# A change to a kernel

A Trainium2 kernel in raw Bass. Each change is traced through the code before it is run; then its result is given, and at the end why.

## The inputs

From the reference program:

~~~python
kernel_name = 'mk_xattn_ffn_d1_seqx_r4_b8bc81'
~~~

The reference program's inputs, by name, type and shape:

~~~text
x: float32 [8, 112, 1024]
ctx_4096: float32 [8, 375, 1024]
L0_xattn_Wq: float32 [1024, 4096]
L0_xattn_Wk: float32 [1024, 512]
L0_xattn_Wv: float32 [1024, 512]
L0_xattn_Wo: float32 [4096, 1024]
L0_ffn_gate_w: float32 [1024, 8]
L0_ffn_up_w: float32 [1024, 2048]
L0_ffn_down_w: float32 [2048, 1024]
L0_ffn_fc1_w: float32 [1024, 512]
L0_ffn_fc2_w: float32 [512, 1024]
L0_ffn_expert_w: float32 [512, 512]
L0_ffn_ln_gamma: float32 [1024]
L0_ffn_ln_beta: float32 [1024]
~~~

## The kernel

This version passes the check below. Parts that the changes do not touch are left out, as marked.

~~~python
from contextlib import ExitStack
import concourse.bass as bass
from concourse import mybir
F32 = mybir.dt.float32
F32R = mybir.dt.float32r
ALU = mybir.AluOpType
ACT = mybir.ActivationFunctionType
AX = mybir.AxisListType
P = 128
B, SQ, HID = 8, 112, 1024
SC = 375
NH, NKV, D = 32, 4, 128
G = NH // NKV
INT, LAT, NE = 2048, 512, 8
KEYS = SC + SQ
KP = 488
# ... lines 17 to 20 left out
ROWS = B * SQ
RT = ROWS // P
PARTS = ((0, 4 * P), (4 * P, ROWS))
HALF = ROWS // 2
NK = HID // P
# ... lines 26 to 28 left out
SLAB = NK * P
# ... lines 30 to 35 left out
P_WO = 0
N_WO_SLABS = 14
P_SEG2 = P_WO + (NKV - 1) * N_WO_SLABS
P_FC1 = P_SEG2 + NK
P_EXP = P_FC1 + LAT // P
P_FC2 = P_EXP + LAT // P // 2
P_FFN = P_FC2 + 4
N_POS = P_FFN
F_PAIRS = INT // (2 * P)
F_BLOCKS = ("A11", "S2", "A12", "S3", "S1", "A22", "S4")
F_TILES = {2: (0, 0), 4: (1, 1), 5: (1, 0), 6: (0, 1)}
# ... lines 47 to 52 left out
W_SUMS = ("T1", "T4", "T3", "T2")
# ... lines 54 to 57 left out
    return [min(max(r * P - b * SQ, 0), SQ) for r in (3, 6)]
def slab_ended(a):
    return PAIR_AT[a // 2] + 1 if a % 2 == 0 else PAIR_AT[a // 2 + 1]
# ... lines 61 to 67 stand in the diff
    paired = [[at[0, 0], at[1, 0], at[0, 1], at[1, 1]]] + [[at[r, 0], at[r, 1]] for r in range(2, RT)]
    return single, paired
def both(what, r):
    return [(what, r, 0), (what, r, 1)]
# ... lines 72 to 80 left out
N_COMB = 7
LAST_QUAD = {3: (0, 1, 2), 4: (3, 4), 5: (5, 6)}
WO_SINGLE, WO_PAIRED = row_products("wo", P_SEG2)
SEG2 = WO_SINGLE + [g for j, tiles in enumerate(WO_PAIRED) for g in tiles + both("n", j)] + weave(
# ... lines 85 to 92 stand in the diff
    return {j: sorted(p for p in last if last[p] == j) for j in last.values()}
C_LAT = N_CTX * B
C_VL = C_LAT + 2 * NKV
# ... lines 96 to 102 stand in the diff
    for g in segment:
        out.append(out[-1] + (g[0] in WITH_HI))
    return out
H_SEG2 = hi_before(SEG2, C_WO)
def xattn_ffn(nc, x, ctxT, slabs, wkv, gate, gamma, beta, out):
    with ExitStack() as top:
        def sb(name, cols, dt=F32):
            return top.enter_context(nc.sbuf_tensor(name, [P, cols], dt))
        def sem(name):
            return top.enter_context(nc.semaphore(name))
        def sems(name, n):
            return [sem(f"{name}{j}") for j in range(n)]
        def dram(name, shape):
            return nc.dram_tensor(name, shape, F32).ap()
# ... lines 117 to 119 left out
        kl_d = dram("k_latents_scratch", (NKV, P, 2, ROWS))
        v_d = dram("v_scratch", (NKV, B, P, 8 * D))
        t_d = dram("output_weight_sums_scratch", (NKV - 1, 4, 2, P, 4, 2 * P))
        x2_d = dram("x2_beta_scratch", (ROWS, HID))
        with nc.sbuf_tensor("act_region", [P, 2 * 2 * NK * KP], F32R) as RA:
            pass
        RA_RAW = sb("act_region_unrounded", 2 * 2 * NK * KP)
# ... lines 127 to 135 stand in the diff
        RAW = sb("slab_raw", 2 * SLAB)
        with nc.sbuf_tensor("tile_region_rounded", [P, 4268], F32R) as FB_R:
            pass
        FB = sb("tile_region", 4268)
        YR = sb("y_region", B * HID)
        ident = sb("ident", P)
        gate_raw = sb("gate_raw", NK * NE)
        small = sb("small", 240)
        def part(t, at, n):
            return t[:, at:at + n]
        def f32(ap):
            return ap.bitcast(F32)
# ... lines 148 to 168 left out
        T_WORDS = 4 * HALF
# ... lines 170 to 177 left out
        X2_ALL = [part(RB, l * NK * ROWS, NK * ROWS).rearrange("p (k n) -> p k n", k=NK) for l in range(2)]
        X2 = [[t[:, :, first:end] for t in X2_ALL] for first, end in PARTS]
        def x2_block(kh, h):
            return [t[:, 4 * kh:4 * kh + 4, h * HALF:(h + 1) * HALF] for t in X2_ALL]
        F_WORDS = 4 * HALF
        F11, F21, F12, F22 = x2_block(0, 0), x2_block(1, 0), x2_block(0, 1), x2_block(1, 1)
        F_T2, F_T3, F_T4 = [[part(RA, (2 * i + l) * F_WORDS, F_WORDS).rearrange("p (k n) -> p k n", k=4) for l in range(2)]
                            for i in range(3)]
        F_ROWS = {"A11": F11, "S2": F_T2, "A12": F21, "S3": F_T3, "S1": F12, "A22": F_T4, "S4": F22}
        F_OUT = {"T2": F_T2, "T3": F_T3, "T1": F12, "T4": F_T4}
# ... lines 188 to 198 stand in the diff
        def s_block(i):
            return [part(RB, S_AT + (2 * i + l) * ROW_BLOCK, ROW_BLOCK).rearrange("p (k n) -> p k n", k=4) for l in range(2)]
        S1, S2, S3 = [s_block(i) for i in range(3)]
        S4 = A21
        S_END = S_AT + 6 * ROW_BLOCK
        assert S_END + SLAB <= SLOT_AT[0] + 2 * QC + 2 * KP
        ROW_OPERAND = {"A11": A11, "A12": A12, "A22": A22, "S1": S1, "S2": S2, "S3": S3, "S4": S4}
        WS = [[part(RC, (2 * s + l) * SLAB, SLAB) for l in range(2)] for s in range(2)]
        WS += [[part(RD, l * SLAB, SLAB) for l in range(2)], [part(RB, 2 * NK * ROWS + l * SLAB, SLAB) for l in range(2)]]
        WW = WS[0:3] + [[part(RB, S_END, SLAB), part(RA, 2 * NK * ROWS, SLAB)]]
# ... lines 209 to 217 left out
        T2, T3, T4 = [t_block(RB, i * 2 * T_WORDS) for i in range(3)]
        T1 = B12
# ... lines 220 to 245 left out
        Y = part(YR, 0, RT * HID).rearrange("p (r e) -> p r e", r=RT)
# ... lines 247 to 254 left out
        rw = small[:, 72:72 + RT]
        lg = small[:, 80:80 + RT * NE]
        top8 = small[:, 144:144 + RT * NE]
        bank = [top.enter_context(nc.psum_tensor(f"bank{j}", [P, 512], F32)) for j in range(8)]
        GB = [bank[7], bank[3], bank[4], bank[5]]
        SB, AV = bank[0:3], bank[5:7]
        order = [GB[j] for j in range(4)]
        LAST_USE = [j for j in range(4) if order[j] is not bank[5]]
        TB = [order[j] for j in LAST_USE]
        LAST_USE.append([j for j in range(4) if order[j] is bank[5]][0])
        RING = [0, 1, 2, 0, 1, 2, 0]
        FREED_BY = [0, 0, 0, 1, 2, 3, 4]
        UNIT_BANKS, LN_BANK = bank[0:7], bank[7]
# ... lines 268 to 281 stand in the diff
        s_sst = sems("weight_sums_stored", 2)
        s_wr = sems("weight_block_loaded", 7)
        s_sum = sems("weight_sums", 2)
# ... lines 285 to 324 left out
        s_mm = sem("group_done")
        s_hi = sem("hi_of_group")
        s_ev = sem("group_taken")
        s_up = sem("up_product_done")
        s_first_p = sem("first_up_product_copied")
        s_upc = sem("up_products_combined")
        s_sq = sem("hidden_block_squared")
        s_hhi = sem("hi_of_hidden_block")
        s_hlo = sem("lo_of_hidden_block")
        s_ur = {name: sem(f"up_block_{name}_loaded") for name in ("A11", "A12", "A21", "A22")}
        s_usum = sem("up_block_sums")
# ... lines 336 to 341 stand in the diff
        s_fthi = sem("hi_of_row_block_sum")
        s_ftlo = sem("lo_of_row_block_sum")
        s_relu = sem("relu_done")
# ... lines 345 to 405 left out
        def _(sp):
            def row_slab(first, kp, eh):
                return slabs[first + 4 * eh:first + 4 * eh + 4, :, 2 * P * kp:2 * P * (kp + 1)].rearrange("m p c -> p m c")
# ... lines 409 to 413 left out
            def slab_no(p):
                return T_WO + (NKV - 1) * NK + p - P_SEG2
            def fc2_slab(a):
                kp, eh = FC2_SLABS[a]
                at = 512 * eh + 2 * P * kp
                return slabs[slab_no(P_FC2):slab_no(P_FFN), :, at:at + 2 * P].rearrange("m p c -> p m c")
            def next_slab(p):
# ... lines 421 to 427 left out
                if p < P_SEG2 + NK:
                    sp.dma_start(rows, row_slab(slab_no(P_SEG2), *ROW_SLABS[p - P_SEG2])).then_inc(s_raw[p % 2], 16)
                    return
                if P_FC2 <= p < P_FFN:
                    sp.dma_start(RAWS[p % 2].rearrange("p (m c) -> p m c", m=4),
                                 fc2_slab(p - P_FC2)).then_inc(s_raw[p % 2], 16)
# ... lines 434 to 557 left out
            def load_y(j):
                r = Y_ORDER[j]
                sp.dma_start(Y[:, r, :], x[r * P:(r + 1) * P, :]).then_inc(s_y[j // 2], 16)
# ... lines 561 to 571 left out
            for n in range(1, NKV * B - 1):
# ... lines 573 to 578 left out
                if j == 0 and kv > 0:
                    sp.wait_ge(s_mm, C_WO + N_WO * (kv - 1) + PAIR_AT[6])
                load_qk((n + 1) // B, (n + 1) % B, n + 1, (n + 1) % 2)
                first = 1 if kv == 0 else 0
# ... lines 583 to 602 left out
                if sums and j == B - 1:
# ... lines 604 to 607 left out
                    if kv < NKV - 2:
                        sp.wait_ge(s_mm, C_WO + N_WO * kv + PAIR_AT[6])
# ... lines 610 to 618 left out
            for j, g in enumerate(SEG2):
                for p in ended.get(j, []):
                    next_slab(p + 6)
                if g[0] == "n" and g[2] == 1:
                    r = g[1]
                    sp.wait_ge(s_x2b, r + 1)
                    sp.dma_start(x2_d[r * P:(r + 1) * P, :], Y[:, r, :]).then_inc(s_x2st, 16)
            def load_x2(r):
                sp.dma_start(XB[r % 3], x2_d[r * P:(r + 1) * P, :]).then_inc(s_xin[r % 3], 16)
            def ffn_slab(j):
                return slabs[slab_no(P_FFN) + j]
            def load_up(p, name):
                m = 2 * p + int(name[1]) - 1
# ... lines 632 to 641 stand in the diff
            for p in range(F_PAIRS):
                more = p + 1 < F_PAIRS
# ... lines 644 to 650 stand in the diff
                        sp.wait_ge(s_ulo, 7 * p + n + 1)
                        load_up(p + 1, name)
# ... lines 653 to 659 stand in the diff
            for r in range(3):
                load_x2(r)
            for r in range(RT - 1):
                sp.wait_ge(s_o, r + 1)
                sp.dma_start(out[r * P:(r + 1) * P, :], Y[:, r, :]).then_inc(s_out, 16)
                if r + 3 < RT:
                    load_x2(r + 3)
            for eh in range(2):
                sp.wait_ge(s_oh, eh + 1)
                sp.dma_start(out[(RT - 1) * P:RT * P, cols_of(eh)], Y[:, RT - 1, cols_of(eh)]).then_inc(s_out, 16)
            sp.wait_ge(s_out, 16 * (RT + 1))
        @block.gpsimd
        def _(pool):
            pool.memset(f32(RD[:, 0:HALF]), 0.0).then_inc(s_warm, 1)
# ... lines 674 to 677 left out
            for n, (free, count) in enumerate([*((q, FREE) for q in (*s_qst, *s_kst, s_vst, s_comb, s_qlo)), (s_avl, 2)]):
                pool.memset(small[:, 212 + n:213 + n], 0.0).then_inc(free, count)
            def slab_lo(p, s, raw):
                pool.wait_ge(s_whi, p + 1)
                pool.tensor_tensor(WS[s][1], RAWS[raw], f32(WS[s][0]), ALU.subtract).then_inc(s_wlo, 1)
            def next_lo(p):
                if p < N_POS:
                    slab_lo(p, slot_of(p), p % 2)
# ... lines 686 to 691 left out
            pool.memset(f32(part(RC, 0, 6 * NKV * D)), 0.0).then_inc(s_pad, 1)
# ... lines 693 to 721 left out
            pool.wait_ge(s_mm, N_UNITS)
# ... lines 723 to 730 left out
            def p_normalise(n, first=0, end=QT):
                for i in range(first, end):
                    pool.wait_ge(s_rec, QT * n + i + 1)
                    pool.tensor_tensor(PR[i][:, 0:KEYS], PR[i][:, 0:KEYS], rrow[:, i:i + 1].broadcast_to([P, KEYS]),
                                       ALU.mult).then_inc(s_pn, 1)
# ... lines 736 to 753 left out
            def basis(i, eh, op):
                r = i if eh else 3 + i
                pool.tensor_tensor(Y[:, r, cols_of(eh)], Y[:, r, cols_of(eh)], Y[:, 3 + i, cols_of(1)], op).then_inc(s_basis, 1)
# ... lines 757 to 782 left out
            pool.wait_ge(s_mm, C_SEG2)
            pool.memset(f32(part(RA, 2 * NK * ROWS, NK * P)), 0.0).then_inc(s_gz, 1)
            pool.wait_ge(s_ev, C_SEG2)
            for i in range(1, B - 1):
                p_normalise((NKV - 1) * B + i + 1)
                basis((i - 1) // 2, (i - 1) % 2, ALU.add)
            for a in range(1, 4):
                next_lo(P_SEG2 + a)
            pool.wait_ge(s_misc, 32)
# ... lines 792 to 798 stand in the diff
                    pool.tensor_tensor(Y[:, r, :], Y[:, r, :], BETA, ALU.add).then_inc(s_x2b, 1)
            def up_sum(step, p, out, a, b, op):
                if step == 1:
# ... lines 802 to 806 left out
            def up_lo(p, n):
                u = 7 * p + n
                pool.wait_ge(s_uhi, u + 1)
                pool.tensor_tensor(F_UNIT[u % 2][1], F_BLOCK[F_SRC[F_BLOCKS[n]]], f32(F_UNIT[u % 2][0]), ALU.subtract).then_inc(s_ulo, 1)
                if n in (0, 2):
# ... lines 812 to 838 stand in the diff
                pool.tensor_tensor(Y[:, r, :], Y[:, r, :], GAMMA, ALU.mult).then_inc(s_gm, 1)
                pool.wait_ge(s_gm, r + 1)
                pool.wait_ge(s_xin[r % 3], 16 * (r // 3 + 1))
                pool.tensor_tensor(Y[:, r, :], Y[:, r, :], XB[r % 3], ALU.add).then_inc(s_o, 1)
        @block.scalar
        def _(act):
            def slab_hi(p, s, raw, c):
                act.wait_ge(s_raw[raw], 8 * p + 16 - 8 * raw)
                act.wait_ge(s_mm, c)
                act.activation(WS[s][0], RAWS[raw], ACT.Copy).then_inc(s_whi, 1)
            def next_hi(p, c):
                if p < N_POS:
                    slab_hi(p, slot_of(p), p % 2, c)
            def hi(c, dst, src, scale=1.0):
                act.wait_ge(s_mm, c + 1)
                act.activation(dst, src, ACT.Copy, scale=scale).then_inc(s_hi, 1)
# ... lines 855 to 860 left out
            def piece_hi(k):
                act.wait_ge(s_piece[k % 3], 16 * (k // 3 + (k % 3 > 0)))
                act.activation(piece(k, 0), PRAW[k % 3], ACT.Copy).then_inc(s_phi, 1)
            for s in range(2):
                act.wait_ge(s_half[s], 16)
                act.activation(part(RB, 512 * s, 512), PRAW[0][:, 512 * s:512 * s + 512], ACT.Copy).then_inc(s_phi, 1)
                act.wait_ge(s_fhalf[s], 16)
                act.activation(HT[0][:, 0, s, 0:SC], CRAW[:, s, :], ACT.Copy).then_inc(s_fhi, 1)
            for k in range(1, 4):
                piece_hi(k)
                act.wait_ge(s_first[k], 16)
                act.activation(HT[0][:, 0, 2 * k:2 * k + 2, 0:SC], CRAW[:, 2 * k:2 * k + 2, :], ACT.Copy).then_inc(s_fhi, 1)
            for k in range(4, NK):
                piece_hi(k)
            def ctx_hi(b, j, freed):
                act.wait_ge(s_ctx, 16 * b)
                if freed is not None:
                    act.wait_ge(s_mm, freed)
                act.activation(HT[j][:, 0, :, 0:SC], CRAW, ACT.Copy).then_inc(s_chi, 1)
# ... lines 880 to 904 left out
            def row_sum_hi(t, raw, steps, units):
                act.wait_ge(s_tr, steps)
                act.wait_ge(s_mm, units)
                act.activation(t[0], raw, ACT.Copy).then_inc(s_thi, 1)
# ... lines 909 to 917 left out
            def block_hi(j, n):
                act.wait_ge(s_wr[n], 16 * (j + 1))
                act.activation(WB[n][0], WRAW[n], ACT.Copy).then_inc(s_bhi, 1)
# ... lines 921 to 957 left out
            def exp(n, i):
# ... lines 959 to 994 left out
            def q_quad(j, r, i, last=False):
                def next_hi(n):
                    act.wait_ge(s_q, N_Q * j + n + 1)
                    if not last:
                        block_hi(j + 1, n)
                    for t in LAST_QUAD.get(n, ()) if last else ():
                        if t == 0:
                            act.wait_ge(s_blo, N_Q * PAIRS)
                        exp(0, t)
                def queries_hi(n, gg, h, src):
                    act.activation(q_half(r, 0, gg, h), batches(src), ACT.Copy, scale=SCALE).then_inc(s_qhi, 1)
                act.wait_ge(s_q, N_Q * j + 1)
                act.wait_ge(s_qlo, FREE + 4 * j - 2)
                act.activation(P1C, GB[0][:, 0:HALF], ACT.Copy).then_inc(s_p1, 1)
# ... lines 1009 to 1031 left out
            def wo_hi(kv, a, done):
                raw, w = a % 2, WW[a % N_WO_SLABS % 4]
                act.wait_ge(s_raw[raw], 8 * (P_WO + N_WO_SLABS * kv + a) + 16 - 8 * raw)
                act.wait_ge(s_mm, done)
                if a == 2:
                    act.wait_ge(s_tst[0], 16 * 4 * (kv + 1))
                act.activation(w[0], RAWS[raw], ACT.Copy).then_inc(s_whi, 1)
            def sum_hi(kv, name, h, steps):
# ... lines 1040 to 1043 left out
                act.activation(x[0][:, 2 * h:2 * h + 2, :], S_RAW[name][h], ACT.Copy).then_inc(s_ahi, 1)
# ... lines 1045 to 1070 left out
            act.activation(GT[:, :, 0:NE], gate_raw[:, :].rearrange("p (k e) -> p k e", k=NK), ACT.Copy).then_inc(s_phi, 1)
            for a in range(1, 4):
                next_hi(P_SEG2 + a, C_SEG2)
            def row_block_hi(name, steps):
                act.wait_ge(s_fstep, steps)
                act.activation(F_OUT[name][0], F_RAW_OF[name], ACT.Copy).then_inc(s_fthi, 1)
            def up_hi(p, n):
                u, name = 7 * p + n, F_BLOCKS[n]
                if name[0] == "A":
                    act.wait_ge(s_ur[name], 16 * (p + 1))
                else:
                    act.wait_ge(s_usum, 4 * p + {"S1": 1, "S2": 2, "S4": 3, "S3": 4}[name])
                if u >= 2:
# ... lines 1084 to 1104 stand in the diff
                if what == "wo_last" and g[2] == 1:
                    sqrt_var(g[1], B + g[1])
                if what == "n":
                    rows_hi(g[1], g[2], c)
                if what in ("fc1", "exp"):
                    first, end = PARTS[g[2]]
# ... lines 1111 to 1117 stand in the diff
                if g[:3] == ("exp", 3, 1):
                    row_block_hi("T2", 5)
                    row_block_hi("T3", 3)
                    row_block_hi("T1", 7)
# ... lines 1122 to 1147 stand in the diff
        @block.vector
        def _(dve):
            chain = [0]
            def link(ins):
# ... lines 1152 to 1154 left out
            def lo(c, h, dst, src, hi_of):
                dve.wait_ge(s_hi, h + 1)
                dve.tensor_tensor(dst, src, f32(hi_of), ALU.subtract).then_inc(s_ev, 1)
# ... lines 1158 to 1168 left out
            def normalise(r, n, dst, src, rows=P):
                reciprocal_sd(r, n, rows)
                dve.tensor_scalar(dst, src, mv[0:rows, r, 0:1], rs[0:rows, r:r + 1],
                                  ALU.subtract, ALU.mult).then_inc(s_xn, 1)
            link(dve.memset(small[:, 208:209], EPS))
            for s in range(2):
                dve.wait_ge(s_phi, s + 1)
                dve.tensor_tensor(part(RB, PIECE + 512 * s, 512), PRAW[0][:, 512 * s:512 * s + 512],
                                  f32(part(RB, 512 * s, 512)), ALU.subtract).then_inc(s_plo, 1)
# ... lines 1178 to 1269 left out
            def av_sums(n, b, a, steps=(0, 1, 2)):
                end1, end2 = block_parts(b)
                src = AV[a][:, 0:QH].rearrange("p (g n) -> p g n", g=4)
                at, heads = b * SQ, slice(4 * a, 4 * a + 4)
# ... lines 1274 to 1355 left out
            def output_products(kv):
                def sum_lo(name, h):
                    x = [t[:, 2 * h:2 * h + 2, :] for t in ROW_OPERAND[name]]
                    dve.wait_ge(s_ahi, 8 * kv + 2 * ROW_SUMS.index(name) + 2 - h)
# ... lines 1360 to 1370 left out
                def product_done(q, i):
                    dve.wait_ge(s_mm, C_WO + N_WO * kv + PAIR_AT[q] + i + 1)
                def add(r, eh, i, op=ALU.add):
                    return dve.tensor_tensor(Y[:, r, cols_of(eh)], Y[:, r, cols_of(eh)], GB[i][:, :], op)
                def take(q, i, *adds):
# ... lines 1376 to 1378 left out
                    ins.then_inc(s_ev, 1)
# ... lines 1380 to 1431 left out
            def half_stats(c, r, eh):
                dve.wait_ge(s_ev, c + 1)
# ... lines 1434 to 1440 left out
            def routing_weights(c):
                dve.tensor_copy(LG2, gb(c)[:, 0:RT * 2 * NE]).then_inc(s_ev, 1)
                dve.wait_ge(s_ev, c + 1)
                parts = LG2.rearrange("p (r e) -> p r e", r=RT)
                link(dve.tensor_tensor(lg.rearrange("p (r e) -> p r e", r=RT), parts[:, :, 0:NE], parts[:, :, NE:2 * NE], ALU.add))
                for r in range(RT):
                    ins = dve.max(top8[:, r * NE:(r + 1) * NE], lg[:, r * NE:(r + 1) * NE])
# ... lines 1448 to 1453 stand in the diff
                     (TB2, TA, f32(F11[0]), ALU.add), (TB2, TB2, f32(F11[1]), ALU.add),
# ... lines 1455 to 1462 stand in the diff
                    dve.tensor_tensor(F_OUT[step][1], F_RAW_OF[step], f32(F_OUT[step][0]), ALU.subtract).then_inc(s_ftlo, 1)
                    return
                if step == 3:
                    dve.wait_ge(s_x2b, RT)
                if step in (5, 7):
                    dve.wait_ge(s_ftlo, 2 if step == 5 else 1)
                if step:
                    dve.wait_ge(s_fstep, step)
                out_, a, b, op = STEPS[step]
                dve.tensor_tensor(out_, a, b, op).then_inc(s_fstep, 1)
            n_of = {g: C_SEG2 + j for j, g in enumerate(SEG2) if g[0] == "n"}
            for j, g in enumerate(SEG2):
                c, what = C_SEG2 + j, g[0]
                if what in ("wo", "wo_last"):
# ... lines 1477 to 1480 left out
                    if what == "wo_last":
                        rows_mean_var(c, r, g[2], B + r)
                        if g[2] == 1:
                            if r >= 2:
                                dve.wait_ge(s_mm, n_of["n", r - 2, 1] + 1)
# ... lines 1486 to 1488 left out
                elif what in ("fc1", "exp"):
                    h = g[2]
                    tiles = MIXED if what == "exp" else LATENT
                    lo(c, H_SEG2[j], tiles[h][1][:, g[1], :], gb(c)[:, 0:PARTS[h][1] - PARTS[h][0]], tiles[h][0][:, g[1], :])
                    for step in ROW_BLOCK_STEPS.get(g[0:3], ()):
                        row_block_step(step)
                elif what == "logit":
                    first, end = PARTS[g[1]]
                    dve.wait_ge(s_mm, c + 1)
                    dve.tensor_copy(LGT[0:2 * NE, first:end], gb(c)[0:2 * NE, 0:end - first]).then_inc(s_ev, 1)
                elif what == "logitT":
                    dve.wait_ge(s_mm, c + 1)
                    routing_weights(c)
                elif what == "fc2":
# ... lines 1503 to 1512 stand in the diff
                dve.wait_ge(s_mm, c + 1)
                dve.tensor_tensor(Y[:, r, cols_of(eh)], Y[:, r, cols_of(eh)], db(c)[:, :], ALU.add).then_inc(s_ev, 1)
            def up_combine(p, k, n, out_, a, op):
# ... lines 1516 to 1559 stand in the diff
                add_down(c, r, eh)
                rows_mean_var(c, r, eh, n)
                if eh == 1 and r < RT - 1:
                    normalise(r, n, Y[:, r, :], Y[:, r, :])
            r = RT - 1
            reciprocal_sd(r, B + RT + r)
            dve.wait_ge(s_gamma, 16)
            dve.wait_ge(s_xin[r % 3], 16 * (r // 3 + 1))
            for eh in range(2):
# ... lines 1569 to 1571 left out
                dve.scalar_tensor_tensor(out=half, in0=half, scalar=rs[:, r:r + 1], in1=XB[r % 3][:, cols_of(eh)],
                                         op0=ALU.mult, op1=ALU.add).then_inc(s_oh, 1)
        @block.tensor
        def _(pe):
            def bank_free(c):
                pe.wait_ge(s_ev, c - 3)
            def three(out_ap, w, a, first, last):
                pe.matmul(out_ap, w[0], a[0], start=first, stop=False)
                pe.matmul(out_ap, w[0], a[1], start=False, stop=False)
                return pe.matmul(out_ap, w[1], a[0], start=False, stop=last)
            def product(s, acts, h, k0, nk, w0, c, c_static):
# ... lines 1583 to 1587 left out
                last.then_inc(s_mm, 1)
            def of_parts(tiles):
                return lambda l, k, h: tiles[h][l][:, k, :]
            def row_product(c, c_static, slabs_of, acts, r):
# ... lines 1592 to 1597 left out
                last.then_inc(s_mm, 1)
            def rows_of_attention(l, k, r):
                return AT[l][:, k, r * P:(r + 1) * P]
            def rows_of_mixed(l, k, r):
                return MIXED[r // 4][l][:, k, r % 4 * P:(r % 4 + 1) * P]
            seen = [-1]
            def slab_split(p):
                if seen[0] < p:
                    seen[0] = p
                    pe.wait_ge(s_wlo, p + 1)
            def transposes(c, src):
# ... lines 1609 to 1611 left out
                last.then_inc(s_mm, 1)
# ... lines 1613 to 1642 left out
            for j in range(1, 4):
                pe.wait_ge(s_plo, j + 2)
                pe.wait_ge(s_flo, j + 2)
                for u in range(NKV):
                    ctx_step(u, 0, 2 * j)
                    last = ctx_step(u, 0, 2 * j + 1)
                    if j == 3:
                        last.then_inc(s_mm, 1)
# ... lines 1651 to 1791 left out
            def output_products(kv):
                c0, taken = C_WO + N_WO * kv, [0] * 4
                for q, (rows, w_name, ride) in enumerate(BLOCK_PAIRS):
                    if rows[0] == "S":
                        pe.wait_ge(s_alo, 8 * kv + 2 * ROW_SUMS.index(rows) + 2)
                    for kp in range(2):
# ... lines 1798 to 1800 left out
                        for i in PAIR_TILES[q]:
                            if kp == 0:
                                pe.wait_ge(s_ev, c0 + taken[i])
# ... lines 1804 to 1813 left out
                            if kp == 1:
                                last.then_inc(s_mm, 1)
# ... lines 1816 to 1839 left out
            for j, g in enumerate(SEG2):
                c, what = C_SEG2 + j, g[0]
# ... lines 1842 to 1850 left out
                elif what == "fc1":
                    pe.wait_ge(s_ev, ev_of["n", g[2]])
                    part_group(c, g, X2, 0, NK, 0)
                elif what == "logit":
                    h = g[1]
                    pe.wait_ge(s_gs, 1)
                    pe.wait_ge(s_ev, ev_of["n", h])
# ... lines 1858 to 1862 left out
                    last.then_inc(s_mm, 1)
                elif what == "logitT":
                    bank_free(c)
                    pe.wait_ge(s_ev, ev_of["logit", 1])
# ... lines 1867 to 1869 left out
                    last.then_inc(s_mm, 1)
                elif what == "exp":
                    pe.wait_ge(s_ev, ev_of["fc1", g[2]])
                    part_group(c, g, LATENT, 0, 4, 4 * (g[1] % 2))
                elif what == "fc2":
                    pe.wait_ge(s_ev, ev_of["exp", g[1] // 4])
                    rows_group(c, g, P_FC2, FC2_SLABS, rows_of_mixed, g[1])
                if what in ("fc1", "exp"):
                    ev_of[what, g[2]] = c + 1
                if what == "logit":
                    ev_of[what, g[1]] = c + 1
# ... lines 1881 to 1887 stand in the diff
                    pe.wait_ge(s_first_p, p + 1)
                if n in (5, 6):
                    pe.wait_ge(s_upc, 7 * p + n - 4)
                if p > 0 and n < 3:
# ... lines 1892 to 1917 stand in the diff
           L0_ffn_down_w, L0_ffn_fc1_w, L0_ffn_fc2_w, L0_ffn_expert_w, L0_ffn_ln_gamma, L0_ffn_ln_beta):
    import numpy as np
    import concourse.bacc as bacc
# ... lines 1921 to 1941 left out
    for name, a in laid.items():
        a = np.ascontiguousarray(a)
        arrays[f"in_{name}"] = a
        args.append(nc.dram_tensor(f"in_{name}", a.shape, mb.dt.from_np(a.dtype), kind="ExternalInput").ap())
    args.append(nc.dram_tensor("out", (ROWS, HID), mb.dt.float32, kind="ExternalOutput").ap())
# ... lines 1947 to 1949 left out
~~~

## The check

Each version is built for the chip and then run in the instruction-level simulator with its race detector on. The run must end, and the outputs must be finite and agree with the reference within bounds. A version can fail by a data race, a semaphore race, a deadlock, NaN or inf, wrong values, a read of memory that it has not written, or a refusal by the build. The simulator fills memory that was never written with NaN and refuses most reads of bytes that still belong to an earlier tile.

## Change 1, to the kernel above

~~~diff
--- before.py
+++ after.py
@@ -61,7 +61,9 @@
 ROW_SLABS = ((0, 0), (0, 1), (1, 0), (1, 1), (2, 0), (3, 0), (2, 1), (3, 1))
 FC2_SLABS = ((0, 0), (1, 0), (0, 1), (1, 1))
 def slot_of(p):
-    return (p - P_SEG2) % 4
+    return (p - P_SEG2 + 2 * (p >= P_EXP)) % 4
+SPLIT_BEHIND = {("fc1", 2, 1): P_EXP, ("fc1", 3, 1): P_EXP + 1, ("logit", 1): P_FC2, ("exp", 0, 0): P_FC2 + 1,
+                ("exp", 1, 1): P_FC2 + 2, ("exp", 3, 1): P_FC2 + 3}
 def row_products(what, p0):
     single = [(what, r, ROW_SLABS[a][1], (p0 + a,)) for a in range(4) for r in range(RT)]
     at = {(r, eh): (what + "_last", r, eh, (p0 + 4 + 2 * eh, p0 + 5 + 2 * eh)) for r in range(RT) for eh in range(2)}
@@ -85,8 +87,15 @@
     [("fc1", m, 0, (P_FC1 + m,)) for m in range(4)], {0: both("n", RT - 1)}) + [
     ("fc1", m, 1, (P_FC1 + m,)) for m in range(4)] + [("logit", 0), ("logit", 1)] + weave(
     [("exp", m, h, (P_EXP + m // 2,)) for m in range(4) for h in range(2)], {0: [("logitT", 0)]}) + [
-    ("fc2", r, eh, (P_FC2 + 2 * eh, P_FC2 + 2 * eh + 1)) for eh in range(2) for r in range(RT)]
+    ("fc2", r, 0, (P_FC2, P_FC2 + 1)) for r in range(RT)]
 DOWN = [(r, eh) for eh in range(2) for r in range(RT)]
+DOWN_SLABS = [(p, eh) for p in range(F_PAIRS - 2) for eh in range(2)] + [(p, eh) for eh in range(2) for p in (F_PAIRS - 2, F_PAIRS - 1)]
+WEAVE = [[1] * 7, [0, 2, 2, 2, 2, 3, 3]] + [[2] * 7] * (F_PAIRS - 5) + [[2] * 7, [1] * 7, [1] * 7]
+WOVEN = []
+for counts in WEAVE[:F_PAIRS]:
+    for count in counts:
+        first = WOVEN[-1].stop if WOVEN else 0
+        WOVEN.append(range(first, first + count))
 DOWN_LAST = [(0, 0), (1, 0), (0, 1), (1, 1)] + [(r, eh) for r in range(2, RT) for eh in range(2)]
 def done_with(segment):
     last = {p: j for j, g in enumerate(segment) if len(g) == 4 for p in g[3]}
@@ -96,7 +105,12 @@
 C_WO = N_UNITS
 C_SEG2 = C_WO + (NKV - 1) * N_WO
 C_FFN = C_SEG2 + len(SEG2)
-C_LAST = C_FFN + (F_PAIRS - 2) * len(DOWN)
+C_DOWN = C_FFN + RT
+C_LAST = C_DOWN + (F_PAIRS - 2) * len(DOWN)
+assert WOVEN[-1].stop == C_LAST - C_FFN
+def woven(p, n):
+    return [(C_FFN + g, *((None, g, 1) if g < RT else ((g - RT) // len(DOWN), *DOWN[(g - RT) % len(DOWN)])))
+            for g in WOVEN[7 * p + n]]
 WITH_HI = ("n", "fc1", "exp")
 def hi_before(segment, start):
     out = [start]
@@ -127,9 +141,7 @@
         with nc.sbuf_tensor("mid_region", [P, 16384], F32R) as RB:
             pass
         RB_RAW = sb("mid_region_unrounded", 16384)
-        with nc.sbuf_tensor("slab_split", [P, 4 * SLAB], F32R) as RC:
-            pass
-        RC_RAW = sb("slab_split_unrounded", 4 * SLAB)
+        RC = sb("slab_split", 4 * SLAB, F32R)
         with nc.sbuf_tensor("small_region", [P, 2048], F32R) as RD:
             pass
         RD_RAW = sb("small_region_unrounded", 2048)
@@ -188,11 +200,10 @@
         F_RAW = [part(FB, i * F_WORDS, F_WORDS).rearrange("p (k n) -> p k n", k=4) for i in range(2)]
         F_RAW_OF = {"T2": F_RAW[1], "T3": F_RAW[0], "T1": F_RAW[0], "T4": F_RAW[1]}
         HID_T = [[part(t, at + l * 2 * ROWS, 2 * ROWS).rearrange("p (m n) -> p m n", m=2) for l in range(2)]
-                 for t, at in ((RA, 6 * F_WORDS), (RC, 0))]
+                 for t, at in ((RC, 0), (RA, 6 * F_WORDS), (RA, 0))]
         F_UNIT = [[part(RA, 2 * NK * ROWS + l * 512, 512) for l in range(2)], [part(RC, 4 * ROWS, 512), part(FB_R, 4 * ROWS, 512)]]
         F_FIRST, F_U = [part(YR, RT * HID + i * HALF, HALF) for i in range(2)]
-        F_TMP = [[part(t, i * HALF, HALF) for i in range(4)] for t in (RC_RAW, FB)]
-        DOWN_RAW = part(FB, 4 * HALF, SLAB)
+        F_U3, F_SUM, F_RELU, F_SQ = [part(FB, i * HALF, HALF) for i in range(4)]
         F_BLOCK = {f"A{i + 1}{j + 1}": part(RAW, (2 * i + j) * 512, 512) for i in range(2) for j in range(2)}
         F_SRC = {"A11": "A11", "S2": "A11", "A12": "A12", "S3": "A11", "S1": "A21", "A22": "A22", "S4": "A12"}
         S_AT = SLOT
@@ -268,14 +279,20 @@
         def gb(c):
             return GB[(c - C_SEG2) % 4]
         DB = [bank[j] for j in (0, 1, 2, 6)]
+        UB = [gb(C_FFN + n) for n in range(4)]
+        def hidden(p):
+            return HID_T[2 if p == F_PAIRS - 1 else p % 2]
         def db(c):
             return DB[(c - C_FFN) % 4]
         def down_slot(d):
-            if d < 2 * F_PAIRS - 2:
+            if d <= 2 * F_PAIRS - 4:
                 return WS[3 - d % 2]
-            return [part(RA, 2 * (d % 2) * F_WORDS + l * SLAB, SLAB) for l in range(2)]
+            region, at = ((RA, 2 * F_WORDS), (RA, 4 * F_WORDS), (RB, NK * ROWS + HID))[d - 2 * F_PAIRS + 3]
+            return [part(region, at + l * SLAB, SLAB) for l in range(2)]
+        def down_raw(d):
+            return part(RAW, SLAB, SLAB) if d == 2 * F_PAIRS - 2 else part(FB, 4 * HALF, SLAB)
         def down_done(p, j):
-            return C_FFN + len(DOWN) * p + j
+            return C_DOWN + len(DOWN) * p + j
         s_x = sem("x_loaded")
         s_raw = sems("slab_loaded", 2)
         s_rawq = sems("query_slabs_loaded", 2)
@@ -336,6 +353,7 @@
         s_uhi = sem("hi_of_up_block")
         s_ulo = sem("lo_of_up_block")
         s_draw = sem("down_slab_loaded")
+        s_draw14 = sem("down_slab_in_block_buffer_loaded")
         s_dhi = sem("hi_of_down_slab")
         s_dlo = sem("lo_of_down_slab")
         s_fstep = sem("steps_of_row_block_sums")
@@ -632,10 +650,14 @@
                 at = (int(name[2]) - 1) * 512
                 sp.dma_start(F_BLOCK[name], ffn_slab(m + m // NK * NK)[:, at:at + 512]).then_inc(s_ur[name], 16)
             def load_down(d):
-                p, eh = d // 2, d % 2
-                sp.wait_ge(s_dlo, d)
-                sp.dma_start(DOWN_RAW.rearrange("p (m c) -> p m c", m=4),
-                             row_slab(slab_no(P_FFN) + NK + p // 4 * 2 * NK, p % 4, eh)).then_inc(s_draw, 16)
+                p, eh = DOWN_SLABS[d]
+                if d == 2 * F_PAIRS - 2:
+                    sp.wait_ge(s_ulo, 7 * (F_PAIRS - 1) + 6)
+                else:
+                    sp.wait_ge(s_dlo, d if d < 2 * F_PAIRS - 2 else d - 1)
+                sp.dma_start(down_raw(d).rearrange("p (m c) -> p m c", m=4),
+                             row_slab(slab_no(P_FFN) + NK + p // 4 * 2 * NK, p % 4, eh)
+                             ).then_inc(s_draw14 if d == 2 * F_PAIRS - 2 else s_draw, 16)
             sp.wait_ge(s_wlo, P_FFN)
             for name in ("A11", "A21", "A22", "A12"):
                 load_up(0, name)
@@ -644,7 +666,7 @@
                 if more:
                     sp.wait_ge(s_ulo, 7 * p + 4)
                     load_up(p + 1, "A11")
-                if p > 0:
+                if more and p > 0:
                     load_down(2 * p)
                 if more:
                     for n, name in ((4, "A21"), (5, "A22"), (6, "A12")):
@@ -653,7 +675,10 @@
                 if p == 0:
                     sp.wait_ge(s_ftlo, 4)
                     load_down(0)
-                load_down(2 * p + 1)
+                if more:
+                    load_down(2 * p + 1)
+            for d in (2 * F_PAIRS - 2, 2 * F_PAIRS - 1):
+                load_down(d)
             sp.wait_ge(s_x2st, 16 * RT)
             sp.wait_ge(s_up, 7 * (F_PAIRS - 1) + 5)
             sp.dma_start(GAMMA, gamma.partition_broadcast(P)).then_inc(s_gamma, 16)
@@ -792,7 +817,10 @@
             ended = done_with(SEG2)
             for j, g in enumerate(SEG2):
                 for p in ended.get(j, []):
-                    next_lo(p + 4)
+                    if p < P_FC1:
+                        next_lo(p + 4)
+                if g[:3] in SPLIT_BEHIND:
+                    next_lo(SPLIT_BEHIND[g[:3]])
                 if g[0] == "wo_last" and g[2] == 1:
                     r = g[1]
                     pool.wait_ge(s_xn, B + r + 1)
@@ -812,27 +840,29 @@
                     pool.wait_ge(s_ulo, u + 1)
             def down_lo(d):
                 pool.wait_ge(s_dhi, d + 1)
-                pool.tensor_tensor(down_slot(d)[1], DOWN_RAW, f32(down_slot(d)[0]), ALU.subtract).then_inc(s_dlo, 1)
+                pool.tensor_tensor(down_slot(d)[1], down_raw(d), f32(down_slot(d)[0]), ALU.subtract).then_inc(s_dlo, 1)
             for p in range(F_PAIRS):
-                last = p == F_PAIRS - 1
                 up_sum(1, p, "A21", "A21", "A22", ALU.add)
                 up_lo(p, 0)
                 up_sum(2, p, "A11", "A21", "A11", ALU.subtract)
                 up_lo(p, 1)
+                if p == 1:
+                    down_lo(0)
                 up_lo(p, 2)
                 up_sum(3, p, "A12", "A12", "A11", ALU.subtract)
                 up_sum(4, p, "A11", "A22", "A11", ALU.subtract)
                 up_lo(p, 3)
-                if p > 0:
+                if 0 < p < F_PAIRS - 1:
                     down_lo(2 * p - 1)
+                if p == F_PAIRS - 1:
+                    down_lo(2 * F_PAIRS - 4)
                 up_lo(p, 4)
-                if last:
-                    down_lo(2 * p)
                 up_lo(p, 5)
                 up_lo(p, 6)
-                if not last:
+                if 0 < p < F_PAIRS - 2:
                     down_lo(2 * p)
-            down_lo(2 * F_PAIRS - 1)
+            for d in range(2 * F_PAIRS - 3, 2 * F_PAIRS):
+                down_lo(d)
             pool.wait_ge(s_gamma, 16)
             for r in range(RT - 1):
                 pool.wait_ge(s_xn, B + RT + r + 1)
@@ -1084,21 +1114,27 @@
                     act.wait_ge(s_up, u - 1)
                 act.activation(F_UNIT[u % 2][0], F_BLOCK[F_SRC[name]], ACT.Copy).then_inc(s_uhi, 1)
             def down_hi(d, freed=None):
-                act.wait_ge(s_draw, 16 * (d + 1))
+                if d == 2 * F_PAIRS - 2:
+                    act.wait_ge(s_draw14, 16)
+                else:
+                    act.wait_ge(s_draw, 16 * (d + 1 - (d == 2 * F_PAIRS - 1)))
                 if freed is not None:
                     act.wait_ge(s_mm, freed)
-                act.activation(down_slot(d)[0], DOWN_RAW, ACT.Copy).then_inc(s_dhi, 1)
+                act.activation(down_slot(d)[0], down_raw(d), ACT.Copy).then_inc(s_dhi, 1)
             def hidden_hi(p, n, i):
                 m, h = F_TILES[n]
-                src_, relu, sq = (F_FIRST, *F_TMP[p > 0][2:4]) if n == 2 else F_TMP[p > 0][1:4]
+                if p == 0 and i == 0:
+                    act.wait_ge(s_ftlo, 3)
                 act.wait_ge(s_upc, 7 * p + {2: 2, 4: 4, 5: 6, 6: 7}[n])
                 if p > 0 or i > 0:
                     act.wait_ge(s_sq, 4 * p + i)
-                act.activation(relu, src_, ACT.Relu).then_inc(s_relu, 1)
+                act.activation(F_RELU, F_FIRST if n == 2 else F_SUM, ACT.Relu).then_inc(s_relu, 1)
                 act.wait_ge(s_sq, 4 * p + i + 1)
-                if p >= 2:
+                if p == 1:
+                    act.wait_ge(s_mm, C_DOWN)
+                elif 2 <= p < F_PAIRS - 1:
                     act.wait_ge(s_mm, down_done(p - 2, len(DOWN)))
-                act.activation(HID_T[p % 2][0][:, m, h * HALF:(h + 1) * HALF], sq, ACT.Copy).then_inc(s_hhi, 1)
+                act.activation(hidden(p)[0][:, m, h * HALF:(h + 1) * HALF], F_SQ, ACT.Copy).then_inc(s_hhi, 1)
             ended = done_with(SEG2)
             for j, g in enumerate(SEG2):
                 c, what = C_SEG2 + j, g[0]
@@ -1111,7 +1147,10 @@
                     hi(c, (MIXED if what == "exp" else LATENT)[g[2]][0][:, g[1], :], gb(c)[:, 0:end - first])
                 if g[:3] != ("wo_last", RT - 1, 1):
                     for p in ended.get(j, []):
-                        next_hi(p + 4, c + 1)
+                        if p < P_FC1:
+                            next_hi(p + 4, c + 1)
+                if g[:3] in SPLIT_BEHIND:
+                    next_hi(SPLIT_BEHIND[g[:3]], c + (what != "logit"))
                 if g == ("n", RT - 1, 1):
                     for p in (P_SEG2 + 6, P_SEG2 + 7):
                         next_hi(p + 4, c + 1)
@@ -1122,26 +1161,32 @@
                     up_hi(0, 0)
             act.wait_ge(s_mm, C_FFN)
             up_hi(0, 1)
-            row_block_hi("T4", 9)
             for p in range(F_PAIRS):
                 last = p == F_PAIRS - 1
                 for n in range(7):
                     if n == 0:
                         act.wait_ge(s_up, 7 * p + 1)
-                        act.activation(F_FIRST, GB[0][:, 0:HALF], ACT.Copy).then_inc(s_first_p, 1)
+                        act.activation(F_FIRST, UB[0][:, 0:HALF], ACT.Copy).then_inc(s_first_p, 1)
+                    if n == 0 and p == 1:
+                        down_hi(0, C_DOWN)
                     if n < 5 or not last:
                         up_hi(p + (n >= 5), (n + 2) % 7)
                     if n in F_TILES:
                         hidden_hi(p, n, list(F_TILES).index(n))
-                    if n == 1 and p > 0:
-                        down_hi(2 * p - 1, down_done(p - 1, 0) if p > 1 else None)
-                    if n == 2 and last:
-                        act.wait_ge(s_up, 7 * p + 2)
-                        down_hi(2 * p)
-                    if n == 4 and not last:
-                        down_hi(2 * p, down_done(p - 1, RT) if p > 0 else None)
-            act.wait_ge(s_up, 7 * F_PAIRS - 3)
-            down_hi(2 * F_PAIRS - 1)
+                    if n == 3 and p == 0:
+                        act.wait_ge(s_mm, C_FFN + 4)
+                        row_block_hi("T4", 9)
+                    if n == 1 and 0 < p < F_PAIRS - 1:
+                        down_hi(2 * p - 1, down_done(p - 1, 0))
+                    if n == 1 and last:
+                        down_hi(2 * F_PAIRS - 4, down_done(F_PAIRS - 3, RT))
+                    if n == 4 and 0 < p < F_PAIRS - 2:
+                        down_hi(2 * p, down_done(p - 1, RT))
+                    if n == 4 and last:
+                        down_hi(2 * F_PAIRS - 3)
+            act.wait_ge(s_up, 7 * F_PAIRS - 1)
+            for d in (2 * F_PAIRS - 2, 2 * F_PAIRS - 1):
+                down_hi(d)
             for r, eh in DOWN_LAST:
                 if eh == 1:
                     sqrt_var(r, B + RT + r)
@@ -1448,6 +1493,11 @@
                 link(ins)
                 best = top8.rearrange("p (r e) -> p r e", e=NE)
                 link(dve.tensor_tensor(rw.rearrange("p (r e) -> p r e", e=1), best[:, :, 0:1], best[:, :, 1:2], ALU.add))
+            def routed_rows(c, src_, r, eh):
+                dve.wait_ge(s_mm, c + 1)
+                dve.tensor_scalar(Y[:, r, :].rearrange("p (m j c) -> p m j c", m=4, j=2)[:, :, eh, :],
+                                  src_[:, :].rearrange("p (m c) -> p m c", m=4), rw[:, r:r + 1], None,
+                                  ALU.mult).then_inc(s_ev, 1)
             TA, TB2 = F_RAW
             STEPS = [(TA, f32(F22[0]), f32(F12[0]), ALU.subtract), (TA, TA, f32(F22[1]), ALU.add),
                      (TA, TA, f32(F12[1]), ALU.subtract),
@@ -1455,8 +1505,8 @@
                      (TA, f32(F22[0]), TB2, ALU.subtract), (TA, TA, f32(F22[1]), ALU.add),
                      (TB2, TB2, f32(F21[0]), ALU.subtract), (TB2, TB2, f32(F21[1]), ALU.subtract)]
             ROW_BLOCK_STEPS = {("fc1", 1, 0): (0,), ("fc1", 2, 0): (1,), ("fc1", 3, 0): (2,), ("exp", 1, 0): (3,), ("exp", 2, 0): (4,),
-                               ("fc2", 0, 0): ("T2",), ("fc2", 1, 0): ("T3",), ("fc2", 2, 0): (5,), ("fc2", 4, 0): (6,),
-                               ("fc2", 5, 0): ("T1",), ("fc2", 6, 0): (7,), ("fc2", 1, 1): (8,)}
+                               ("fc2", 0, 0): ("T2",), ("fc2", 1, 0): ("T3",), ("fc2", 2, 0): (5,), ("fc2", 3, 0): (6,),
+                               ("fc2", 4, 0): ("T1",), ("fc2", 5, 0): (7,), ("fc2", 6, 0): (8,)}
             def row_block_step(step):
                 if step in F_OUT:
                     dve.wait_ge(s_fthi, F_SUMS.index(step) + 1)
@@ -1503,10 +1553,7 @@
                     r, eh = g[1], g[2]
                     if r == eh == 0:
                         dve.wait_ge(s_x2st, 16 * RT)
-                    dve.wait_ge(s_mm, c + 1)
-                    dve.tensor_scalar(Y[:, r, :].rearrange("p (m j c) -> p m j c", m=4, j=2)[:, :, eh, :],
-                                      gb(c)[:, :].rearrange("p (m c) -> p m c", m=4), rw[:, r:r + 1], None,
-                                      ALU.mult).then_inc(s_ev, 1)
+                    routed_rows(c, gb(c), r, eh)
                     for step in ROW_BLOCK_STEPS.get(g[0:3], ()):
                         row_block_step(step)
             def add_down(c, r, eh):
@@ -1516,44 +1563,47 @@
                 dve.wait_ge(s_up, 7 * p + n + 1)
                 if p > 0 or k > 1:
                     dve.wait_ge(s_upc, 7 * p + k - 1)
-                dve.tensor_tensor(out_, a, GB[n % 4][:, 0:HALF], op).then_inc(s_upc, 1)
+                dve.tensor_tensor(out_, a, UB[n % 4][:, 0:HALF], op).then_inc(s_upc, 1)
             def hidden_square(p, n, i):
-                src_, relu, sq = (F_FIRST, *F_TMP[p > 0][2:4]) if n == 2 else F_TMP[p > 0][1:4]
                 dve.wait_ge(s_relu, 4 * p + i + 1)
                 if p > 0 or i > 0:
                     dve.wait_ge(s_hlo, 4 * p + i)
-                dve.scalar_tensor_tensor(out=sq, in0=src_, scalar=0.0, in1=relu, op0=ALU.max, op1=ALU.mult).then_inc(s_sq, 1)
+                dve.scalar_tensor_tensor(out=F_SQ, in0=F_FIRST if n == 2 else F_SUM, scalar=0.0, in1=F_RELU, op0=ALU.max,
+                                         op1=ALU.mult).then_inc(s_sq, 1)
             def hidden_lo(p, n, i):
                 m, h = F_TILES[n]
-                x = [t[:, m, h * HALF:(h + 1) * HALF] for t in HID_T[p % 2]]
+                x = [t[:, m, h * HALF:(h + 1) * HALF] for t in hidden(p)]
                 dve.wait_ge(s_hhi, 4 * p + i + 1)
-                dve.tensor_tensor(x[1], F_TMP[p > 0][3], f32(x[0]), ALU.subtract).then_inc(s_hlo, 1)
+                dve.tensor_tensor(x[1], F_SQ, f32(x[0]), ALU.subtract).then_inc(s_hlo, 1)
             for p in range(F_PAIRS):
-                U3_, OUT_ = F_TMP[p > 0][0:2]
                 for n in range(7):
                     if n == 1:
                         dve.wait_ge(s_first_p, p + 1)
                         up_combine(p, 1, n, F_U, F_FIRST, ALU.add)
-                        if p == 0:
-                            row_block_step("T4")
                     if n == 2:
                         up_combine(p, 2, n, F_FIRST, F_FIRST, ALU.add)
                     if n == 3:
-                        up_combine(p, 3, n, U3_, F_U, ALU.add)
+                        up_combine(p, 3, n, F_U3, F_U, ALU.add)
                     if n == 4:
-                        up_combine(p, 4, n, OUT_, U3_, ALU.add)
+                        up_combine(p, 4, n, F_SUM, F_U3, ALU.add)
                         up_combine(p, 5, n, F_U, F_U, ALU.add)
                     if n >= 5:
                         dve.wait_ge(s_sq, 4 * p + n - 3)
                     if n == 5:
-                        up_combine(p, 6, n, OUT_, U3_, ALU.subtract)
+                        up_combine(p, 6, n, F_SUM, F_U3, ALU.subtract)
                     if n == 6:
-                        up_combine(p, 7, n, OUT_, F_U, ALU.add)
-                    for i in range(2):
-                        if 1 <= p < F_PAIRS - 1:
-                            j = 2 * n + i
-                            add_down(C_FFN + len(DOWN) * (p - 1) + j, *DOWN[j])
-                        if n in F_TILES:
+                        up_combine(p, 7, n, F_SUM, F_U, ALU.add)
+                    if n == 4 and p == 0:
+                        row_block_step("T4")
+                    groups = woven(p, n)
+                    for i in range(max(len(groups), 2)):
+                        if i < len(groups):
+                            c, q, r, eh = groups[i]
+                            if q is None:
+                                routed_rows(c, db(c), r, eh)
+                            else:
+                                add_down(c, r, eh)
+                        if n in F_TILES and i < 2:
                             (hidden_square, hidden_lo)[i](p, n, list(F_TILES).index(n))
             for j, (r, eh) in enumerate(DOWN_LAST):
                 c, n = C_LAST + j, B + RT + r
@@ -1881,7 +1931,7 @@
             def up_product(p, n):
                 u, name = 7 * p + n, F_BLOCKS[n]
                 if p == 0 and n < 4:
-                    pe.wait_ge(s_ev, max(c for c in range(C_SEG2, C_FFN) if (c - C_SEG2) % 4 == n) + 1)
+                    pe.wait_ge(s_ev, C_FFN + n - 3)
                 if p == 0 and n in (1, 3, 4, 5):
                     pe.wait_ge(s_ftlo, {1: 1, 3: 2, 4: 3, 5: 4}[n])
                 if n == 4:
@@ -1892,26 +1942,39 @@
                     pe.wait_ge(s_upc, 7 * (p - 1) + 5 + n)
                 pe.wait_ge(s_ulo, u + 1)
                 for k in range(4):
-                    last = three(GB[n % 4][:, 0:HALF], [F_UNIT[u % 2][l][:, k * P:(k + 1) * P] for l in range(2)],
+                    last = three(UB[n % 4][:, 0:HALF], [F_UNIT[u % 2][l][:, k * P:(k + 1) * P] for l in range(2)],
                                  [F_ROWS[name][l][:, k, :] for l in range(2)], k == 0, k == 3)
                 last.then_inc(s_up, 1)
             def down_product(c, r, eh, pairs):
                 if c >= C_FFN + 4:
                     bank_free(c)
                 for p in pairs:
+                    d = DOWN_SLABS.index((p, eh))
                     pe.wait_ge(s_hlo, 4 * p + (3 if r < 3 else 4))
-                    pe.wait_ge(s_dlo, 2 * p + eh + 1)
-                    w = [t.rearrange("p (m k c) -> p m k c", m=4, k=2) for t in down_slot(2 * p + eh)]
+                    pe.wait_ge(s_dlo, d + 1)
+                    w = [t.rearrange("p (m k c) -> p m k c", m=4, k=2) for t in down_slot(d)]
                     for k in range(2):
-                        last = three(db(c)[:, :], [HID_T[p % 2][l][:, k, r * P:(r + 1) * P] for l in range(2)],
+                        last = three(db(c)[:, :], [hidden(p)[l][:, k, r * P:(r + 1) * P] for l in range(2)],
                                      [w[l][:, :, k, :] for l in range(2)], p == pairs[0] and k == 0, p == pairs[-1] and k == 1)
+                last.then_inc(s_mm, 1)
+            def routed_product(c, r):
+                if c >= C_FFN + 4:
+                    bank_free(c)
+                slab_split(P_FC2 + 3)
+                for a in range(2):
+                    w = [t.rearrange("p (m k c) -> p m k c", m=4, k=2) for t in WS[slot_of(P_FC2 + 2 + a)]]
+                    for k in range(2):
+                        last = three(db(c)[:, :], [rows_of_mixed(l, 2 * a + k, r) for l in range(2)],
+                                     [w[l][:, :, k, :] for l in range(2)], a == k == 0, a == k == 1)
                 last.then_inc(s_mm, 1)
             for p in range(F_PAIRS):
                 for n in range(7):
                     up_product(p, n)
-                    if 1 <= p < F_PAIRS - 1:
-                        for j in (2 * n, 2 * n + 1):
-                            down_product(C_FFN + len(DOWN) * (p - 1) + j, *DOWN[j], (p - 1,))
+                    for c, q, r, eh in woven(p, n):
+                        if q is None:
+                            routed_product(c, r)
+                        else:
+                            down_product(c, r, eh, (q,))
             for j, (r, eh) in enumerate(DOWN_LAST):
                 down_product(C_LAST + j, r, eh, (F_PAIRS - 2, F_PAIRS - 1))
 def kernel(x, ctx_4096, L0_xattn_Wq, L0_xattn_Wk, L0_xattn_Wv, L0_xattn_Wo, L0_ffn_gate_w, L0_ffn_up_w,
~~~

### Trace

1. The hunks in order.
- `slot_of` shifts by 2 from P_EXP. `SPLIT_BEHIND` gives the split points of slabs 54 to 59.
- SEG2 loses the seven fc2 groups with eh=1. `DOWN_SLABS` and `WEAVE`/`WOVEN` are new, as are `C_DOWN` and `woven`.
- RC becomes one F32R tensor, and RC_RAW goes.
- HID_T becomes three buffers. F_U3/F_SUM/F_RELU/F_SQ sit at FB 0..1792.
- `UB`, `hidden`, `down_slot` and `down_raw` are new or moved. `s_draw14` is new.
- SP, Pool, ACT, DVE and PE loops are rescheduled. T4's hi and lo parts move, and routed groups run inside pair 0.

2. Counts. The constants are P_SEG2=42, P_FC1=50, P_EXP=54, P_FC2=56, P_FFN=60, F_PAIRS=8, RT=7. WEAVE sums to 7+14+3·14+14+7+7 = 91. C_LAST-C_FFN = 7+6·14 = 91, so the assert holds. Pair 0 carries groups 0..6 (routed). Pair 1 carries 7..20 (down of pair 0, none at n=0). Pairs 2 to 5 carry 14 each. Pair 6 carries 77..83 (down 5, eh=0) and pair 7 carries 84..90 (down 5, eh=1).

3. Are slots overwritten too early? Slots of 50..53 are 0,1,2,3; those of 54..59 are 2,3,0,1,2,3. Slab 54 replaces 52 behind fc1(2,1), at c+1. 55 replaces 53 behind fc1(3,1). 56 replaces 50 at logit 1 with count c, well after fc1(0,1). 57 replaces 51 behind exp(0,0). 58 replaces 54 behind exp(1,1), its last reader. 59 replaces 55 behind exp(3,1). The `p < P_FC1` guard stops the old path at slab 53, so every slab is split once and in order on ACT and Pool. SP still reaches `next_slab(59)` from p=53. Its wait lines are left out, but each raw half is freed by the split two slabs back, and none of those splits needs a later SP action.

4. PSUM. UB[n]=gb(C_FFN+n) was last used by group C_FFN+n-4, and `pe.wait_ge(s_ev, C_FFN + n - 3)` covers exactly that. DB is banks 0, 1, 2, 6, disjoint from 7, 3, 4, 5. Groups from C_FFN+4 use bank_free. The first four follow `up_product(0, n)`, whose s_ev wait puts all earlier DVE evacuations but the last few fc2 ones, in GB banks, behind them.

5. Routed operands. Groups 0..6 read WS[2] (58) and WS[3] (59) after `slab_split(P_FC2 + 3)`, with K index 2a+k matching FC2_SLABS (0,1),(1,1). MIXED's placement is left out. T2 and T3 at RA 0..7168 were already written while MIXED was live, and its 7168 words fit RA 7168..14336. The new waits agree: T4 hi (RA 7168..10752) waits for C_FFN+4, the end of rows 0..3, and HID_T[1] at 10752 waits for C_DOWN. WS[3] is rewritten by `down_hi(0, C_DOWN)`, WS[2] by d=1 with down_done(0,0)=C_DOWN.

6. Does the FB scratch collide with the row sums? F_RAW[0] is FB 0..1792, last read as T1's raw. ACT waits `s_ftlo, 3` before its first relu. DVE's first F_SQ write waits on s_relu, and its F_U3 write at n=3 follows that in turn, so T1's lo read is ordered before both. F_RAW[1] holds T4 until ftlo 4, and load_down(0) waits for that before FB 1792..2816. The DVE steps run 5, 6, T1, 7, 8 at fc2(2..6,0). T1 waits for fstep 7 and T4 for 9, as the sums need.

7. Is there a cycle in pair 0? ACT at n=3 waits for s_up 4 in up_hi(0,5), then for group 3. PE runs up(0,3) then group 3, with no further ACT demand. T4 hi follows, then DVE's T4 lo after combines 4 and 5, which need up(0,4) only. PE's up(0,5) waits for ftlo 4 after that. Hidden block n=2 needs group 2 evacuated in DVE order, and PE issues it right after up(0,2). No cycle.

8. Pair 1. SP stops at load_down(1) for dlo 1, having already loaded all of pair 1's up blocks. Pool does up_lo(1,0) and (1,1), then down_lo(0). ACT supplies d=0 after up(1,0) and C_DOWN. PE's groups 7, 8 come behind up(1,1) and need dlo 1. Group 14 at n=4 needs dlo 2, which Pool gives after up_lo(1,3). ACT's d=2 at n=4 waits for C_DOWN+7, through group 13, which PE issues behind up(1,4). Three groups at n=5 need s_ev of group 13 at most. That closes.

9. Middle and late pairs. d=10 goes at p=5, n=4, after pair 4's eh=0 groups (PE n≤3). d=11 goes at p=6, n=1 after pair 4, and its lo part precedes pair 7. d=12 at p=7, n=1 waits for group 83. Hidden p=6 waits for down_done(4,14), finished in p=5. ACT and Pool both order d as 0..15.

10. The relocated last buffers.
- Hidden 7 at RA 0..3584 replaces S2, and upc 7p+2 implies up(7,2), so n=1 is over.
- d=13 at RA 3584..5632 replaces S3, and it follows hidden_hi(7,4), which implies up(7,4).
- d=14 at RA 7168..9216 replaces A22 after s_up 55, which is n=5 done.
- d=15 at RB 8192..10240 lies in the lo rows of F11 and F12, last read at n=4.
- GAMMA and XB addresses are left out. The offset NK*ROWS+HID looks like the place just past GAMMA, but that is not shown.

11. Raw loads. d=14 lands in RAW 1024..2048, blocks A21 and A22, after ulo 55 (n=5 split). The remaining S4 reads A12 at 512. d=15 waits for dlo 14. ACT expects s_draw 16·15, and loads 0..13 plus 15 make 240. The separate semaphore keeps the two in-flight loads apart, as the Trainium skill's DMA page asks of one semaphore per in-flight slot.

12. DVE read-after-write on Y. Down group 7+r reads row r written by routed group r, seven groups earlier. bank_free guarantees group c-4 was evacuated before s_mm c+1, so this is ordered by semaphore. C_LAST+2 against C_LAST-7 is wider still. The x2 store wait stays at fc2(0,0).

13. RC as a single F32R tensor keeps its size and order. Printed users go through f32() where they need it, and RC_RAW's printed use is removed. A left-out use would be a name error, and none is shown.

14. Weighing. No fault is found. The riskiest new access is T4's hi write over MIXED during the routed groups, closed by `act.wait_ge(s_mm, C_FFN + 4)` as far as the placement can be inferred. Next is d=15 beside the unseen GAMMA and XB. The forecast is a pass.

Verdict before the run: it passes the check (chance of passing: 84 in 100).

### Result

The version passed the check. It also gave the right result on a Trainium2 chip.

## Why change 1 passed

A near version failed with a data race:

~~~text
RaceCondition: Single-core race (core 0)
READ(slab_split) without proper synchronization with prior op WRITE(slab_split) which is Activation instruction #972, but this READ is only synchronized with Activation instructions through #971.
Prior Instruction I-4343 : ACT Activation wait:S[up_block_sums]>=2 out=[dt.float32r@slab_split_set+3584:[[4096, 128], [1, 512]]] in=[dt.float32@slab_raw_set:[[2048, 128], [1, 512]], 0, 1, 0] func=ActivationFunctionType.Copy  update:S[hi_of_up_block]++1
[cut]
~~~

From that version to this one:

~~~diff
--- before.py
+++ after.py
@@ -62,5 +62,7 @@
 FC2_SLABS = ((0, 0), (1, 0), (0, 1), (1, 1))
 def slot_of(p):
-    return (p - P_SEG2) % 4
+    return (p - P_SEG2 + 2 * (p >= P_EXP)) % 4
+SPLIT_BEHIND = {("fc1", 2, 1): P_EXP, ("fc1", 3, 1): P_EXP + 1, ("logit", 1): P_FC2, ("exp", 0, 0): P_FC2 + 1,
+                ("exp", 1, 1): P_FC2 + 2, ("exp", 3, 1): P_FC2 + 3}
 def row_products(what, p0):
     single = [(what, r, ROW_SLABS[a][1], (p0 + a,)) for a in range(4) for r in range(RT)]
@@ -816,5 +818,8 @@
             for j, g in enumerate(SEG2):
                 for p in ended.get(j, []):
-                    next_lo(p + 4)
+                    if p < P_FC1:
+                        next_lo(p + 4)
+                if g[:3] in SPLIT_BEHIND:
+                    next_lo(SPLIT_BEHIND[g[:3]])
                 if g[0] == "wo_last" and g[2] == 1:
                     r = g[1]
@@ -1143,5 +1148,8 @@
                 if g[:3] != ("wo_last", RT - 1, 1):
                     for p in ended.get(j, []):
-                        next_hi(p + 4, c + 1)
+                        if p < P_FC1:
+                            next_hi(p + 4, c + 1)
+                if g[:3] in SPLIT_BEHIND:
+                    next_hi(SPLIT_BEHIND[g[:3]], c + (what != "logit"))
                 if g == ("n", RT - 1, 1):
                     for p in (P_SEG2 + 6, P_SEG2 + 7):
~~~

The easiest place to break is slab placement for the woven routed groups. `routed_product` reads slabs 58 and 59 while pair 0's up units already use RC. There `F_UNIT[1][0]` is RC 3584..4096, and `HID_T[0]` is RC 0..3584.

`return (p - P_SEG2 + 2 * (p >= P_EXP)) % 4` puts 58 and 59 in `WS[2]` (RD) and `WS[3]` (RB), outside RC. Slabs 56 and 57 take the RC slots, and their readers end before `act.wait_ge(s_mm, C_FFN)` lets `up_hi(0, 1)` write.

The near version kept `(p - P_SEG2) % 4`, so 58 and 59 sat in `WS[0]` and `WS[1]`. The lo half of `WS[1]` is RC 3072..4096. The message's write, 512 words at `slab_split_set+3584` after `S[up_block_sums]>=2`, is `up_hi(0, 1)`. The reader is cut from the message; it is likely the tensor engine's group 0 reading slab 59's lo half, issued before `up_product(0, 1)`. A reported missing order is also an overwrite of live weights.

The deciding rule comes from the message: a read must be ordered with the prior write to the same bytes. The overlap comes from the code. `SPLIT_BEHIND` makes the new slots safe to fill: 54 waits for `fc1(2,1)`, the last reader of 52, and 59 for `exp(3,1)`, the last reader of 55.

The trace in hindsight. The forecast was right. Steps 3 and 5 decided it: they give slots 2,3,0,1,2,3 and place slabs 58 and 59 in `WS[2]` and `WS[3]`. Neither says that `WS[0]` and `WS[1]` would collide with `F_UNIT[1]` and `HID_T[0]` in RC, the risk the near version shows, and step 14 ranks another access first.

Step 5 is false in "T4 hi (RA 7168..10752)": hi is RA 7168..8960, and lo runs to 10752.

MIXED's placement in steps 5 and 14 was inferred. Steps 3, 10 and 13 leaned on left-out SP waits, GAMMA and XB addresses, and RC_RAW uses. The simulator pass and the correct chip result show no fault from these there, but do not reveal the addresses.

To carry over. When products are moved from one phase into the next, list every buffer the next phase writes and check it against the slots that hold the moved products' weights, not only against their activations and PSUM banks.
